# A change to a kernel

A Trainium2 kernel in Tile. Each change is traced through the code before it is run; then its result is given, and at the end why.

## The inputs

From the reference program:

~~~python
kernel_name = 'mk_gnn_resnorm_d1_gnn_r8_220b8f'
_drawn_inputs = setup_inputs
def setup_inputs(seed: int=0):
    np.random.seed(seed)
    _w = jnp.asarray
    def _rec_inputs():
        import jax
        import jax.numpy as jnp
        _gk = jax.random.key(seed)
        x = -0.0005121 + 1.001 * jax.random.normal(jax.random.fold_in(_gk, 1), (6250, 64), jnp.float32)
        _s = jax.random.randint(jax.random.fold_in(_gk, 2), (100000,), 0, 6250, jnp.int32)
        _d = jax.random.randint(jax.random.fold_in(_gk, 3), (100000,), 0, 6250, jnp.int32)
        _loop = jnp.arange(6250, dtype=jnp.int32)
        src = jnp.concatenate([_s, _d, _loop])
        dst = jnp.concatenate([_d, _s, _loop])
        _o = jnp.argsort(dst, stable=True)
        src = src[_o]
        dst = dst[_o]
        edge_attr_64 = -8.16379e-05 + 0.999858 * jax.random.normal(jax.random.fold_in(_gk, 11), (206250, 64), jnp.float32)
        return (x, src, dst, edge_attr_64)
    x, src, dst, edge_attr_64 = _rec_inputs()
    def _L0_gnn_setup():
        import jax, jax.numpy as jnp
        import numpy as np
        N = 6250
        EG = 200000
        IN = 64
        OUT = 64
        H = 4
        D = OUT // H
        key = jax.random.key(seed)
        ks = jax.random.split(key, 12)
        s = 1.0 / np.sqrt(IN)
        return {'x': jax.random.normal(ks[0], (N, IN), jnp.float32), 'edge_attr': jax.random.normal(ks[1], (EG, IN), jnp.float32), 'edge_index': jax.random.randint(ks[2], (2, EG), 0, N, jnp.int32), 'Wq': jax.random.uniform(ks[3], (OUT, IN), jnp.float32, -s, s), 'bq': jax.random.uniform(ks[4], (OUT,), jnp.float32, -s, s), 'Wk': jax.random.uniform(ks[5], (OUT, IN), jnp.float32, -s, s), 'bk': jax.random.uniform(ks[6], (OUT,), jnp.float32, -s, s), 'We': jax.random.uniform(ks[7], (OUT, IN), jnp.float32, -s, s), 'be': jax.random.uniform(ks[8], (OUT,), jnp.float32, -s, s), 'Wv': jax.random.uniform(ks[9], (OUT, IN), jnp.float32, -s, s), 'bv': jax.random.uniform(ks[10], (OUT,), jnp.float32, -s, s)}
    _L0_gnn_all = _L0_gnn_setup()
    _L0_gnn_in = {k: v for k, v in _L0_gnn_all.items() if k in ('Wq', 'bq', 'Wk', 'bk', 'We', 'be', 'Wv', 'bv')}
    del _L0_gnn_all
    return {'x': x, 'src': src, 'dst': dst, 'edge_attr_64': edge_attr_64, 'L0_gnn_Wq': _L0_gnn_in['Wq'], 'L0_gnn_bq': _L0_gnn_in['bq'], 'L0_gnn_Wk': _L0_gnn_in['Wk'], 'L0_gnn_bk': _L0_gnn_in['bk'], 'L0_gnn_We': _L0_gnn_in['We'], 'L0_gnn_be': _L0_gnn_in['be'], 'L0_gnn_Wv': _L0_gnn_in['Wv'], 'L0_gnn_bv': _L0_gnn_in['bv']}
def setup_inputs(seed=0):
    import zlib
    import numpy as np
    out = dict(_drawn_inputs(seed))
    spreads = {}
    factors = {'L0_gnn_bq': 2.919}
    for name, (base, spread) in spreads.items():
        noise = np.random.default_rng([zlib.crc32(name.encode()), seed]).standard_normal(out[name].shape)
        drawn = base * np.exp(spread * noise) if base else spread * noise
        out[name] = jnp.asarray(drawn.astype(out[name].dtype))
    for name, factor in factors.items():
        out[name] = (out[name] * factor).astype(out[name].dtype)
    return out
~~~

## The kernel

This version passes the check below.

~~~python
from contextlib import ExitStack
import concourse.bass as bass
import concourse.tile as tile
from concourse import mybir
from concourse._compat import with_exitstack
F32 = mybir.dt.float32
BF16 = mybir.dt.bfloat16
I32 = mybir.dt.int32
AF = mybir.ActivationFunctionType
OP = mybir.AluOpType
AX = mybir.AxisListType
P = 128
N = 6250
C = 64
H = 4
D = C // H
E = 206250
T = -(-E // P)
G = 8
NG = -(-T // G)
STEPS = [(g, 2) for g in range(0, NG - 8, 2)] + [(g, 1) for g in range(NG - 8, NG)]
NS = len(STEPS)
NR2 = 112
ONES = NS - 8
LG = 2
RG = 16
NB = 50
NR = P * NB
RING = 8
STEP = 31
SLACK = 27
BATCHES = 16, 32, 47
KEYS = 26 * 8
W = 42
CB = 10
KVB = 5
XG = 4
TB = 4
PAD = N
SPARE = N + 1
TABLES = 4
BIG = N // P
REST = N - BIG * P
def tiles_of(g):
    return min(G, T - g * G)
def tiles_in(s):
    return sum(tiles_of(g) for g in groups_of(s))
def groups_of(s):
    return range(STEPS[s][0], STEPS[s][0] + STEPS[s][1])
AHEAD = 3
BATCH = 4
FIRST = 2 * AHEAD + 1
LAST = (NG - FIRST + 1) // 4
CUTS = 0, 4, 7, 10, 13, 16, 19, 22, 25
MOST = 4
PIECES = (0, 1), (2, 3), (4, 5), (6, 7)
def place_of(g):
    s = max(s for s in range(NS) if STEPS[s][0] <= g)
    return s, (g - STEPS[s][0]) * G
def is_picked(g, j):
    return g % 2 == 1 and FIRST <= g < FIRST + 4 * LAST and j >= tiles_of(g) - 2
def about_where(g):
    return STEP * g + g // 32
def layer_norm(nc, pool, acc, p, b):
    mean = pool.tile([P, b], F32, name="mean")[:p]
    nc.vector.tensor_reduce(mean, acc, axis=AX.X, op=OP.add)
    nc.vector.tensor_scalar(mean, mean, 1.0 / C, None, op0=OP.mult)
    nc.vector.tensor_sub(acc, acc, mean[:, :, None].to_broadcast([p, b, C]))
    sq = pool.tile([P, b, C], F32, name="sq")[:p]
    nc.scalar.activation(sq, acc, AF.Square)
    var = pool.tile([P, b], F32, name="var")[:p]
    nc.vector.tensor_reduce(var, sq, axis=AX.X, op=OP.add)
    nc.vector.tensor_scalar(var, var, 1.0 / C, 1e-5, op0=OP.mult, op1=OP.add)
    nc.scalar.activation(var, var, AF.Sqrt)
    nc.vector.reciprocal(var, var)
    nc.vector.tensor_mul(acc, acc, var[:, :, None].to_broadcast([p, b, C]))
@with_exitstack
def tile_gnn(ctx: ExitStack, tc: tile.TileContext, x, xT, wT, bias, beT, weT, eT, src, src_rows, dst,
             dst_rows, out):
    nc = tc.nc
    consts = ctx.enter_context(tc.tile_pool(name="consts", bufs=1))
    dram = ctx.enter_context(tc.tile_pool(name="dram", bufs=1, space=bass.MemoryType.DRAM))
    ctx.enter_context(tc.manual_schedule())
    kv_tab = dram.tile([NR, 2 * C], F32, name="kv_tab")
    q3_tab = dram.tile([NR, 3 * C], BF16, name="q3_tab")
    key_tab = dram.tile([NR2, 2 * G * P], BF16, name="key_tab")
    kv_v = kv_tab.rearrange("(p b) c -> p b c", p=P)
    q3_v = q3_tab.rearrange("(p b) (i c) -> p b i c", p=P, i=3)
    src_i = consts.tile([P, T], I32, name="src_i")
    dst_i = consts.tile([P, T], I32, name="dst_i")
    kvs = [consts.tile([P, 2 * G, 2 * C], F32, name=f"kv{i}") for i in range(KVB)]
    def kv_of(g):
        s = max(s for s in range(NS) if STEPS[s][0] <= g)
        j = (g - STEPS[s][0]) * G
        return kvs[s % KVB][:, j:j + G, :]
    diff = consts.tile([P, P], I32, name="diff")
    nc.gpsimd.iota(diff, pattern=[[1, P]], base=0, channel_multiplier=-1)
    row_i = consts.tile([P, 1], I32, name="row_i")
    nc.gpsimd.iota(row_i, pattern=[[0, 1]], base=0, channel_multiplier=1)
    ident = consts.tile([P, P], F32, name="ident")
    ident_b = consts.tile([P, P], BF16, name="ident_b")
    row = consts.tile([P, 1], F32, name="row")
    row3 = consts.tile([P, 1], F32, name="row3")
    from_row = consts.tile([P, 1], F32, name="from_row")
    upper = consts.tile([P, 1], F32, name="upper")
    half_b = consts.tile([P, 1], BF16, name="half_b")
    row_b = consts.tile([P, 1], BF16, name="row_b")
    minus_row3 = consts.tile([P, 1], F32, name="minus_row3")
    one_p = consts.tile([P, 1], F32, name="one_p")
    ones_b = consts.tile([3, P], BF16, name="ones_b")
    key = consts.tile([P, T, 2], BF16, name="key")
    key_i = consts.tile([P, KEYS], I32, name="key_i")
    base = consts.tile([2, NR2], I32, name="base")
    above = consts.tile([P, 7, 32], F32, name="above")
    below = consts.tile([P, 7, 32], F32, name="below")
    n_wide = consts.tile([1, 1], I32, name="n_wide")
    we_sb = consts.tile([P, 2 * C], F32, name="we_sb")
    be_p = consts.tile([3, G, C], BF16, name="be_p")
    wkv = consts.tile([P, 2, 2 * C], F32, name="wkv")
    w2 = consts.tile([P, 2 * C], F32, name="w2")
    bkv_p = consts.tile([3, 2, 2 * C], BF16, name="bkv_p")
    parts = consts.tile([P, NB // 2, 3, 2, C], BF16, name="parts")
    be_col = consts.tile([P, 1], F32, name="be_col")
    acc = consts.tile([P, RING, C], F32, name="acc")
    loads = ctx.enter_context(tc.tile_pool(name="loads", bufs=4))
    windows = ctx.enter_context(tc.tile_pool(name="windows", bufs=8))
    B = BIG + 1
    y = consts.tile([P, B, C], F32, name="y")
    y_flat = y.rearrange("p b c -> p (b c)")
    early = y_flat.bitcast(BF16)
    early_to = [early[:3 * W, k * G * P:(k + 1) * G * P].rearrange("p (j e) -> p j e", j=G) for k in range(4)]
    early_from = early[:, 4 * G * P:4 * G * P + BATCH * P]
    early_odd = y_flat[:, 2 * G * P + BATCH * P // 2:][:, :BATCH * P].bitcast(I32)
    ET, QW, at = {}, {}, {}
    SRC, FROM, ODD, KB, TO = ({} for _ in range(5))
    def fetch_edges(q):
        lo, hi = q * LG * G // 2, min((q + 1) * LG * G, T) // 2
        et = loads.tile([P, LG * G // 2, P], F32, name="et")
        nc.sync.dma_start(et[:, :hi - lo, :], eT[:, lo:hi, :])
        for g in range(q * LG, min((q + 1) * LG, NG)):
            ET[g] = et[:, (g % LG) * G // 2:(g % LG + 1) * G // 2, :]
    def fetch_queries(g):
        if g % RG == 0:
            for i in range(2):
                _, vs = nc.values_load_multi_w_load_instructions(
                    base[i:i + 1, g // 2:(g + RG) // 2], engines=[mybir.EngineType.SP], min_val=0,
                    max_val=N, skip_runtime_bounds_check_because="the least of some destinations")
                for k, v in enumerate(vs):
                    at[g + 2 * k + i] = v
        QW[g] = windows.tile([3 * W, C], BF16, name="qw")
        nc.sync.dma_start(QW[g], q3_tab[bass.ds(at[g], W), :].rearrange("n (i c) -> (n i) c", i=3))
    def fetch_sources(m, pool):
        if m < LAST:
            SRC[m] = pool.tile([P, BATCH * P], I32, name="srcs")
            nc.sync.dma_start(SRC[m], src_rows[m:m + 1, :].to_broadcast([P, BATCH * P]))
    def sources(m, from_, odd):
        if m < LAST:
            FROM[m], ODD[m] = from_, odd
            nc.scalar.activation(FROM[m], SRC[m], AF.Identity, bias=from_row, scale=0.5)
            nc.vector.tensor_scalar(ODD[m], SRC.pop(m), 1, None, op0=OP.bitwise_and)
    def fetch_keys(g, pool):
        n = tiles_of(g) * P
        KB[g] = pool.tile([3 * W, G * P], BF16, name="kb", bufs=4)
        nc.sync.dma_start(KB[g][:, :n], key_tab[g // 2:g // 2 + 1, g % 2 * G * P:][:, :n]
                          .to_broadcast([3 * W, n]))
    def onehot_rows(g, to):
        n = tiles_of(g)
        TO[g] = to
        nc.scalar.activation(TO[g][:, :n, :],
                             KB.pop(g)[:, :n * P].rearrange("p (j e) -> p j e", j=n),
                             AF.Square, bias=minus_row3[:3 * W])
    def onehot_rows_rest(g):
        n = tiles_of(g)
        nc.scalar.activation(TO[g][:, :n, :], TO[g][:, :n, :], AF.Relu, bias=one_p[:3 * W],
                             scale=-1.0)
    def keys(t0):
        n = min(KEYS, T - t0)
        nc.vector.tensor_scalar(key_i[:, :n], dst_i[:, t0:t0 + n], P - 1, None, op0=OP.bitwise_and)
        nc.vector.tensor_copy(key[:, t0:t0 + n], key_i[:, :n, None].to_broadcast([P, n, 2]))
    with tc.tile_pool(name="nodes", bufs=1) as nodes, \
            tc.tile_pool(name="chunks", bufs=2) as chunks, \
            tc.tile_pool(name="npsum", bufs=4, space=bass.MemoryType.PSUM) as npsum:
        nc.vector.memset(acc, 0.0)
        about_i = nodes.tile([NG // 2, 2], I32, name="about_i")
        nc.gpsimd.iota(about_i, pattern=[[STEP, 2]], base=0, channel_multiplier=2 * STEP)
        from_i = nodes.tile([P, 7, 32], I32, name="from_i")
        nc.gpsimd.iota(from_i, pattern=[[32 * STEP + 1, 7], [STEP, 32]], base=P - SLACK,
                       channel_multiplier=0)
        over_i = nodes.tile([P, 6], I32, name="over_i")
        nc.gpsimd.iota(over_i, pattern=[[-16, 6]], base=-16, channel_multiplier=1)
        three_i = nodes.tile([P, W], I32, name="three_i")
        nc.gpsimd.iota(three_i, pattern=[[-3, W]], base=-3, channel_multiplier=1)
        src_x = nodes.tile([P, XG * G], I32, name="src_x")
        nc.scalar.dma_start(src_x, src[:, :XG * G])
        w_sb = nodes.tile([C + 1, 3 * C], F32, name="w_sb")
        nc.sync.dma_start(w_sb[:C, :], wT)
        nc.sync.dma_start(w_sb[C:C + 1, :], bias)
        tables = ExitStack()
        tab = tables.enter_context(tc.tile_pool(name="tables", bufs=1))
        xT_sb = tab.tile([C + 1, NR], F32, name="xT_sb")
        rows_i = tab.tile([NR2, 2, G * P], I32, name="rows_i")
        key_rows = tab.tile([NR2, 2, G * P], BF16, name="key_rows")
        for i in range(NB // CB):
            s = slice(i * CB * P, (i + 1) * CB * P)
            (nc.scalar, nc.sync)[i % 2].dma_start(xT_sb[:C, s], xT[:, s])
            nc.vector.memset(xT_sb[C:C + 1, s], 1.0)
            if i == 0:
                nc.vector.tensor_scalar(w_sb[:, :C], w_sb[:, :C], 1.0 / D ** 0.5, None, op0=OP.mult)
        nc.vector.memset(wkv, 0.0)
        for i in range(2):
            nc.sync.dma_start(wkv[i * C:(i + 1) * C, i, :], wT[:, :2 * C])
        bkv_all = nodes.tile([P, 2 * C], F32, name="bkv_all")
        nc.sync.dma_start(bkv_all, bias[:, :2 * C].to_broadcast([P, 2 * C]))
        bkv_sb = nodes.tile([3, 2 * C], F32, name="bkv_sb")
        nc.sync.dma_start(bkv_sb, bias[:, :2 * C].to_broadcast([3, 2 * C]))
        be_sb = nodes.tile([3, C], F32, name="be_sb")
        nc.sync.dma_start(be_sb, beT.to_broadcast([3, C]))
        for i in range(2):
            nc.sync.dma_start(be_col[i * C:(i + 1) * C, :], beT.rearrange("o c -> c o"))
        nc.vector.memset(we_sb, 0.0)
        nc.sync.dma_start(we_sb[:C, :C], weT)
        nc.sync.dma_start(we_sb[C:, C:], weT)
        x_rows = kvs[KVB - 1].rearrange("p t (u c) -> p (t u) c", u=2)
        XS = [x_rows[:, g * G:(g + 1) * G, :] for g in range(XG)]
        for g in range(XG):
            for j in range(G):
                nc.gpsimd.indirect_dma_start(
                    out=XS[g][:, j, :], out_offset=None, in_=x[:, :],
                    in_offset=bass.IndirectOffsetOnAxis(ap=src_x[:, g * G + j:g * G + j + 1], axis=0))
        nc.vector.tensor_scalar(ident, diff, 0.0, None, op0=OP.is_equal)
        nc.vector.tensor_copy(ident_b, ident)
        nc.vector.tensor_copy(row, row_i)
        about = nodes.tile([NG // 2, 2], F32, name="about")
        nc.vector.tensor_copy(about, about_i)
        over = nodes.tile([P, 6], F32, name="over")
        nc.vector.tensor_scalar(over, over_i, -0.5, None, op0=OP.is_gt)
        more32 = nodes.tile([P, 1], F32, name="more32")
        nc.vector.tensor_reduce(more32, over, axis=AX.X, op=OP.add)
        nc.vector.tensor_scalar(about, about, more32[:NG // 2], None, op0=OP.add)
        three = nodes.tile([P, W], F32, name="three")
        nc.vector.tensor_scalar(three, three_i, -0.5, None, op0=OP.is_gt)
        nc.vector.tensor_reduce(row3, three, axis=AX.X, op=OP.add)
        nc.vector.tensor_scalar(row3, row3, 3.0, None, op0=OP.mult)
        nc.vector.tensor_scalar(minus_row3, row3, -1.0, None, op0=OP.mult)
        nc.vector.tensor_scalar(from_row, row, -float(NB // 2), P + 0.75, op0=OP.mult, op1=OP.add)
        nc.vector.tensor_scalar(upper, row, C - 0.5, None, op0=OP.is_gt)
        nc.vector.tensor_copy(row_b, row_i)
        nc.vector.tensor_scalar(row_i, row_i, 1, None, op0=OP.arith_shift_right)
        nc.vector.tensor_scalar(half_b, row_i, P + 1.0, None, op0=OP.add)
        nc.vector.memset(one_p, 1.0)
        nc.vector.memset(ones_b, 1.0)
        def three_parts(out_, values, n, times):
            part = nodes.tile([3, n], BF16, name="part", bufs=2)
            mask = nodes.tile([3, 1], F32, name="mask", bufs=2)
            cut = nodes.tile([3, n], F32, name="cut", bufs=2)
            nc.vector.memset(cut, 0.0)
            for i in range(3):
                nc.vector.tensor_copy(part, values)
                nc.vector.tensor_scalar(mask, row[:3], float(i), None, op0=OP.is_equal)
                nc.vector.scalar_tensor_tensor(cut, part, mask, cut, op0=OP.mult, op1=OP.add)
                if i < 2:
                    nc.vector.tensor_sub(values, values, part)
            nc.vector.tensor_copy(out_, cut[:, None, :].to_broadcast([3, times, n]))
        def weights():
            nc.vector.tensor_scalar(wkv[:, :, :C], wkv[:, :, :C], 1.0 / D ** 0.5, None, op0=OP.mult)
            nc.vector.tensor_scalar(bkv_all[:, :C], bkv_all[:, :C], 1.0 / D ** 0.5, None, op0=OP.mult)
            nc.vector.tensor_add(w2, wkv[:, 0], wkv[:, 1])
            nc.vector.tensor_scalar(bkv_sb[:, :C], bkv_sb[:, :C], 1.0 / D ** 0.5, None, op0=OP.mult)
        most = nodes.tile([NR2, 2], F32, name="most")
        least = nodes.tile([NR2, 2], F32, name="least")
        def destinations():
            turned = npsum.tile([2, NR2], F32, name="ps")
            nc.tensor.transpose(turned, least, ident[:NR2, :NR2])
            nc.vector.tensor_copy(base, turned)
            nc.vector.tensor_sub(most, most, least)
            nc.vector.tensor_scalar(most, most, W - 0.5, None, op0=OP.is_gt)
            off = nodes.tile([NG // 2, 2], F32, name="off")
            nc.vector.tensor_sub(about, least[:NG // 2], about)
            nc.vector.tensor_scalar(off, about, SLACK + 0.5, None, op0=OP.is_gt)
            nc.vector.tensor_add(most[:NG // 2], most[:NG // 2], off)
            nc.vector.tensor_scalar(off, about, -SLACK - 0.5, None, op0=OP.is_lt)
            nc.vector.tensor_add(most[:NG // 2], most[:NG // 2], off)
            wide = nodes.tile([NR2, 1], F32, name="wide")
            nc.vector.tensor_reduce(wide, most, axis=AX.X, op=OP.add)
            one = nodes.tile([NR2, 1], F32, name="one")
            nc.vector.memset(one, 1.0)
            for i in range(2):
                nc.vector.tensor_scalar(key_rows[:, i], rows_i[:, i], least[:, i:i + 1], 3.0,
                                        op0=OP.subtract, op1=OP.mult)
            nc.sync.dma_start(key_tab, key_rows.rearrange("p i e -> p (i e)"))
            return wide, one
        def masks():
            nc.vector.tensor_scalar(from_i, from_i, P - 1, None, op0=OP.bitwise_and)
            from_f = nodes.tile([P, 7, 32], F32, name="from_f")
            nc.vector.tensor_copy(from_f, from_i)
            nc.vector.tensor_scalar(above, from_f, row, None, op0=OP.is_le)
            nc.vector.tensor_scalar(below, from_f, row, None, op0=OP.is_gt)
        q3 = nodes.tile([P, NB, 3, C], BF16, name="q3")
        late = []
        def rest_of_q():
            q, two = late.pop(0)
            nc.scalar.activation(q3[:, two, 1], q, AF.Copy)
            nc.vector.tensor_sub(q3[:, two, 2], q, q3[:, two, 1])
        for i in range(NB // CB):
            bs = slice(i * CB, (i + 1) * CB)
            kv_sb = chunks.tile([P, CB, 2 * C], F32, name="kv_sb")
            for b in range(0, CB, 2):
                two = slice(i * CB + b, i * CB + b + 2)
                ps = npsum.tile([P, 2, 3 * C], F32, name="ps")
                for u in range(2):
                    c0 = (i * CB + b + u) * P
                    nc.tensor.matmul(ps[:, u, :], xT_sb[:, c0:c0 + P], w_sb, start=True, stop=True)
                nc.scalar.activation(kv_sb[:, b:b + 2, :], ps[:, :, :2 * C], AF.Copy)
                q = ps[:, :, 2 * C:]
                nc.scalar.activation(q3[:, two, 0], q, AF.Copy)
                nc.vector.tensor_sub(q, q, q3[:, two, 0])
                late.append((q, two))
                if len(late) > 1:
                    rest_of_q()
                if i == 3 and b == 0:
                    nc.vector.tensor_reduce(most, rows_i, axis=AX.X, op=OP.max)
                if i == 3 and b == 6:
                    nc.vector.tensor_reduce(least, rows_i, axis=AX.X, op=OP.min)
            nc.sync.dma_start(kv_v[:, bs, :], kv_sb)
            if i == 0:
                nc.sync.dma_start(rows_i, dst_rows)
            if i == 2:
                nc.sync.dma_start(src_i, src)
                nc.sync.dma_start(dst_i, dst)
        rest_of_q()
        wide, one = destinations()
        pw = npsum.tile([1, 1], F32, name="ps")
        nc.tensor.matmul(pw, wide, one, start=True, stop=True)
        nc.vector.tensor_copy(n_wide, pw)
        tables.close()
        later = ExitStack()
        late_pool = later.enter_context(tc.tile_pool(name="later", bufs=1))
        x_nodes = late_pool.tile([P, NB, C], F32, name="x_nodes")
        nc.vector.memset(x_nodes[3 * P // 4:], 0.0)
        nc.sync.dma_start(q3_v, q3)
        for g in range(4):
            fetch_keys(g, late_pool)
        nc.sync.dma_start(x_nodes[:N // NB], x.rearrange("(p b) c -> p b c", b=NB))
        fetch_sources(0, late_pool)
        weights()
        for q in range(2):
            fetch_edges(q)
        for g in range(4):
            fetch_queries(g)
        for b in range(RING):
            nc.sync.dma_start(acc[:, b, :], x[b * P:(b + 1) * P, :])
        def x_turned(g, h):
            tp = npsum.tile([P, 2, P], F32, name="tp", bufs=2)
            for u in range(2):
                j = 4 * h + 2 * u
                nc.tensor.transpose(tp[:, u, :], XS[g][:, j:j + 2, :].rearrange("p j c -> p (j c)"),
                                    ident)
            xe = nodes.tile([P, 2, P], F32, name="xe", bufs=2)
            nc.scalar.activation(xe, tp, AF.Copy)
            return xe
        def first_kv(g, h, xe):
            pv = npsum.tile([P, 4, 2 * C], F32, name="pv", bufs=2)
            for u in range(2):
                nc.tensor.matmul(pv[:, 2 * u:2 * u + 2, :], xe[:, u, :], wkv, start=True, stop=True)
            nc.vector.tensor_add(kv_of(g)[:, 4 * h:4 * h + 4, :], pv,
                                 bkv_all[:, None, :].to_broadcast([P, 4, 2 * C]))
        def parts_of_x(i, part):
            us = slice(i * 5, (i + 1) * 5)
            xu = x_nodes.rearrange("p (u t) c -> p u t c", t=2)[:, us]
            if part == 2:
                nc.vector.tensor_sub(parts[:, us, 2], xu, parts[:, us, 1])
            else:
                nc.scalar.activation(parts[:, us, part], xu, AF.Copy)
                if part == 0:
                    nc.vector.tensor_sub(xu, xu, parts[:, us, 0])
        order = [(g, h) for g in range(XG) for h in range(2)]
        xe = x_turned(*order[0])
        for i, gh in enumerate(order):
            following = x_turned(*order[i + 1]) if i + 1 < len(order) else None
            first_kv(*gh, xe)
            xe = following
            if i % 2 == 0:
                onehot_rows(i // 2, early_to[i // 2])
                onehot_rows_rest(i // 2)
            if i == 1:
                sources(0, early_from, early_odd)
                keys(0)
            if i < 5:
                parts_of_x(i, 0)
            if 1 <= i < 6:
                parts_of_x(i - 1, 1)
            if 2 <= i < 7:
                parts_of_x(i - 2, 2)
        three_parts(be_p, be_sb, C, G)
        three_parts(bkv_p, bkv_sb, 2 * C, 2)
        masks()
        later.close()
    def edge_values(pe, et, n):
        nc.tensor.matmul(pe[:, :n, :], ones_b, be_p[:, :n, :], start=True, stop=False,
                         skip_group_check=True)
        for u in range(n // 2):
            nc.tensor.matmul(pe[:, 2 * u:2 * u + 2, :], et[:, u, :], we_sb, start=False,
                             stop=u == n // 2 - 1, skip_group_check=True)
    def gather_kv(g, j):
        t = g * G + j
        return nc.gpsimd.indirect_dma_start(
            out=kv_of(g)[:, j, :], out_offset=None, in_=kv_tab[:, :],
            in_offset=bass.IndirectOffsetOnAxis(ap=src_i[:, t:t + 1], axis=0))
    for g in range(XG, 2 * KVB):
        for j in range(G):
            if not is_picked(g, j):
                gather_kv(g, j)
    rv = nc.values_load(n_wide[0:1, 0:1], min_val=0, max_val=NR2 * 4)
    with tc.If(rv == 0) as branch:
        with tc.tile_pool(name="work", bufs=2) as work, \
                tc.tile_pool(name="accp", bufs=1) as accp, \
                tc.tile_pool(name="fixed", bufs=1, space=bass.MemoryType.PSUM) as fixed, \
                tc.tile_pool(name="psum", bufs=1, space=bass.MemoryType.PSUM) as psum:
            OH, OF, EB, TERM, MSG, SCORE, HOT = ({} for _ in range(7))
            still = fixed.tile([P, 4 * P], F32, name="still")
            col = still[:, :C].bitcast(BF16)
            block2 = still[:, C:C + NB].bitcast(BF16).rearrange("p (b c) -> p b c", c=2)
            nc.tensor.transpose(col, row_b[:, 0:1].to_broadcast([P, P]), ident_b)
            nc.tensor.transpose(still[:, C:C + NB].bitcast(BF16), half_b[:2 * NB].to_broadcast([2 * NB, P]),
                                ident_b[:2 * NB, :2 * NB])
            room = fixed.tile([P, 4 * P], F32, name="room")
            pa = room[:, :C]
            rooms = room[:, 4 * C:].rearrange("p (j c) -> p j c", j=2)
            px = [fixed.tile([P, 4 * P], F32, name=f"pick{k}") for k in range(2)]
            xs = [accp.tile([P, 4 * P], F32, name=f"x{k}") for k in range(2)]
            ee = fixed.tile([P, G // 2, P], F32, name="ee")
            qq = fixed.tile([P, G // 2, P], F32, name="qq")
            qe = [fixed.tile([P, G, C], F32, name=f"qe{k}") for k in range(2)]
            def pairs(ap):
                return ap.rearrange("p (a b) -> p a b", b=2)
            def from_odd():
                return (work.tile([P, BATCH * P], BF16, name="from"),
                        work.tile([P, BATCH * P], I32, name="odd"))
            def pieces(g):
                return [(g // 4, c) for c in PIECES[g % 4]] if 0 <= g < 4 * LAST else []
            def hots(m, c):
                lo, hi = CUTS[c], CUTS[c + 1]
                HOT[m, c] = work.tile([P, MOST, BATCH * P], BF16, name="hot", bufs=4)
                shape = [P, hi - lo, BATCH * P // 2, 2]
                nc.vector.tensor_tensor(
                    HOT[m, c][:, :hi - lo].rearrange("p b (a c) -> p b a c", c=2),
                    pairs(FROM[m])[:, None].to_broadcast(shape),
                    block2[:, lo:hi, None, :].to_broadcast(shape), op=OP.is_equal)
            def picks(todo):
                for mc in todo:
                    m, c = mc
                    for u in range(CUTS[c], CUTS[c + 1]):
                        for k in range(3):
                            product(px[m % 2], parts[:, u, k].rearrange("p t c -> p (t c)"),
                                             HOT[mc][:, u - CUTS[c], :], start=u == 0 and k == 0,
                                             stop=u == NB // 2 - 1 and k == 2)
                for mc in todo:
                    HOT.pop(mc)
            def picked(m):
                nc.vector.scalar_tensor_tensor(xs[m % 2], ODD.pop(m), upper, px[m % 2], op0=OP.is_equal,
                                               op1=OP.mult)
            def picked_kv(m, i):
                product(rooms, ones_b, bkv_p, start=True, stop=False, skip_group_check=True)
                for j in range(2):
                    product(rooms[:, j], xs[m % 2][:, (2 * i + j) * P:(2 * i + j + 1) * P], w2,
                                     start=False, stop=j == 1, skip_group_check=True)
            def place_kv(m, i):
                g = FIRST + 4 * m + 2 * i
                n = tiles_of(g)
                nc.scalar.activation(kv_of(g)[:, n - 2:n, :], rooms, AF.Copy)
            def lots(s):
                some = []
                for g in groups_of(s):
                    js = [j for j in range(tiles_of(g)) if not is_picked(g, j)]
                    some += [(g, js[:len(js) // 2]), (g, js[len(js) // 2:])]
                return some
            mark = []
            def product(*aps, **kw):
                mark.append(nc.tensor.matmul(*aps, **kw))
            def behind(ins, other):
                tc.add_manual_dep(ins.ins, other.ins.name, mybir.DependencyInfo(
                    mybir.DependencyClass.Sync, mybir.DependencyReason.DATA), reason="lots")
            def gather(lot):
                (g, js), after = lot
                for j in js:
                    ins = gather_kv(g, j)
                    if j == js[0]:
                        behind(ins, after)
            def edges(g):
                n = tiles_of(g) // 2
                product(ee[:, :n, :], we_sb, ET[g][:, :n, :], start=True, stop=True)
            def biased(g):
                n = tiles_of(g) // 2
                EB[g] = work.tile([P, G // 2, P], F32, name="eb")
                nc.scalar.activation(EB[g][:, :n], ee[:, :n], AF.Identity, bias=be_col)
            def queries(g):
                n = tiles_of(g)
                for u in range(2):
                    product(qq[u * C:(u + 1) * C, :n // 2, :], QW[g], TO[g][:, u:n:2, :],
                                     start=True, stop=True)
            def terms(g):
                n = tiles_of(g) // 2
                TERM[g] = work.tile([P, G // 2, P], F32, name="term")
                nc.vector.tensor_mul(TERM[g][:, :n], EB.pop(g)[:, :n], qq[:, :n])
            def turn(g):
                for u in range(tiles_of(g) // 2):
                    nc.tensor.transpose(qe[g % 2][:, 2 * u:2 * u + 2, :].rearrange("p j c -> p (j c)"),
                                        TERM[g][:, u, :], ident)
            def onehot_edges(s):
                n, t0 = tiles_in(s), STEPS[s][0] * G
                OH[s] = work.tile([P, 2 * G, P], BF16, name="of")
                shape = [P, n, P // 2, 2]
                nc.vector.tensor_tensor(OH[s].rearrange("p t (a c) -> p t a c", c=2)[:, :n],
                                        pairs(col)[:, None].to_broadcast(shape),
                                        key[:, t0:t0 + n, None, :].to_broadcast(shape),
                                        op=OP.is_equal)
            def products(g):
                n = tiles_of(g)
                prod = work.tile([P, G, C], F32, name="prod", bufs=1)
                nc.vector.tensor_mul(prod[:, :n, :], kv_of(g)[:, :n, :C], qe[g % 2][:, :n, :])
                SCORE[g] = work.tile([P, G, H], F32, name="score", bufs=3)
                score = SCORE[g][:, :n]
                nc.vector.tensor_reduce(score, prod[:, :n, :].rearrange("p g (h d) -> p g h d", h=H),
                                        axis=AX.X, op=OP.add)
                nc.vector.tensor_scalar(score, score, -5.0, 5.0, op0=OP.max, op1=OP.min)
            def weigh(g):
                score = SCORE[g][:, :tiles_of(g)]
                nc.scalar.activation(score, score, AF.Exp)
            def message(g):
                s, k = place_of(g)
                if k == 0:
                    MSG[s] = work.tile([P, 2 * G, C], F32, name="msg")
                n = tiles_of(g)
                nc.vector.tensor_mul(MSG[s][:, k:k + n, :].rearrange("p g (h d) -> p g h d", h=H),
                                     kv_of(g)[:, :n, C:].rearrange("p g (h d) -> p g h d", h=H),
                                     SCORE[g][:, :n, :, None].to_broadcast([P, n, H, D]))
            def widen(s):
                n = tiles_in(s)
                if s <= ONES:
                    OF[s] = work.tile([P, 2 * G, P], F32, name="off", bufs=1)
                else:
                    OF[s] = OF[ONES][:, (s - ONES) % 2 * G:][:, :G]
                nc.scalar.activation(OF[s][:, :n, :], OH.pop(s)[:, :n, :], AF.Copy)
            def pa_of(s):
                return {NS - 3: px[0][:, :C], NS - 2: px[1][:, :C]}.get(s, pa)
            def sums(s, between=None):
                n = tiles_in(s)
                for j in range(n):
                    if j == n // 2 and between is not None:
                        between.append(mark[-1])
                    product(pa_of(s), OF[s][:, j, :], MSG[s][:, j, :], start=j == 0, stop=j == n - 1,
                                     skip_group_check=True)
            def mask_of(mask, s):
                g = STEPS[s][0]
                return mask[:, g // 32, g % 32:g % 32 + 1]
            def first_row(s):
                return about_where(STEPS[s][0]) - SLACK
            def add(s):
                b = first_row(s) // P
                for k, mask in ((b, above), (b + 1, below)):
                    if 0 <= k < BIG + 1:
                        slot = acc[:, k % RING]
                        nc.vector.scalar_tensor_tensor(slot, pa_of(s), mask_of(mask, s), slot,
                                                       op0=OP.mult, op1=OP.add)
            stats = accp.tile([P, B, 2], F32, name="stats")
            rstd = accp.tile([P, B], F32, name="rstd")
            due = {b: min([s for s in range(NS) if first_row(s) >= (b + 1) * P] + [NS])
                   for b in range(B)}
            assert due[B - 3] <= NS - 4 and due[B - 2] < NS and first_row(NS - 1) // P == B - 1
            assert BATCHES[-1] == B - 2
            def close(b):
                slot = acc[:, b % RING]
                nc.vector.tensor_copy(y[:, b, :], slot)
                if b + RING < B:
                    n = P if b + RING < BIG else REST
                    nc.sync.dma_start(slot[:n], x[(b + RING) * P:(b + RING) * P + n, :])
            def spreads(b):
                six = work.tile([P, 6], F32, name="six")
                nc.vector.bn_stats(six, y[:, b, :])
                nc.vector.bn_aggr(stats[:, b, :], six)
            def roots(lo, hi):
                nc.vector.tensor_scalar(rstd[:, lo:hi], stats[:, lo:hi, 1], 1e-5, None, op0=OP.add)
                nc.scalar.activation(rstd[:, lo:hi], rstd[:, lo:hi], AF.Sqrt)
            def scales(lo, hi):
                nc.vector.reciprocal(rstd[:, lo:hi], rstd[:, lo:hi])
            def norm(b):
                nc.vector.tensor_scalar(y[:, b, :], y[:, b, :], stats[:, b, 0:1], rstd[:, b:b + 1],
                                        op0=OP.subtract, op1=OP.mult)
                n = P if b < BIG else REST
                nc.sync.dma_start(out[b * P:b * P + n, :], y[:n, b, :])
            def last_add(s):
                nc.vector.scalar_tensor_tensor(y[:, B - 1, :], pa, mask_of(above, s), y[:, B - 1, :],
                                               op0=OP.mult, op1=OP.add)
            closed, scaled, normed = 0, 0, 0
            step_of = {g: s for s in range(NS) for g in groups_of(s)}
            ends = {groups_of(s)[-1]: s for s in range(NS)}
            fetch_sources(1, work)
            for g in range(4, 6):
                fetch_keys(g, work)
            fetch_edges(2)
            for g in range(2):
                edges(g)
                biased(g)
                queries(g)
                terms(g)
            turn(0)
            edges(2)
            biased(2)
            for mc in pieces(0):
                hots(*mc)
            for g in range(NG + 1):
                now, before = g < NG, g > 0
                i, m = g % 4, g // 4
                todo, ahead = pieces(g), pieces(g + 1)
                first, second, third, going, where = None, None, None, [], []
                if now and g >= 2:
                    s = step_of[g]
                    going = lots(s + KVB - 1) if s + KVB - 1 < NS else []
                    if g == groups_of(s)[0]:
                        going = going[:2]
                        first, second = going or (None, None)
                    else:
                        going = going[2:]
                        second, third = going or (None, None)
                if g % LG == 0 and g + 3 * LG < NG:
                    fetch_edges(g // LG + 3)
                if i == 0 and m:
                    fetch_sources(m + 1, work)
                if g + 4 < NG:
                    fetch_queries(g + 4)
                if g + 6 < NG:
                    fetch_keys(g + 6, work)
                done = ends.get(g - 3)
                if NG - 2 <= g < NG:
                    message(g - 1)
                if g == NG - 1:
                    add(NS - 4)
                    add(NS - 3)
                if now:
                    products(g)
                for mc in ahead[:1]:
                    hots(*mc)
                if done is not None and g < NG - 1:
                    add(done)
                if i == 0 and 0 < m <= LAST:
                    picked(m - 1)
                if first is not None:
                    where.append(mark[-1])
                if g + 3 < NG:
                    edges(g + 3)
                if i in (1, 3) and 4 <= g < 4 * LAST + 4:
                    picked_kv(m - 1, i // 2)
                picks(todo)
                if second is not None:
                    where.append(mark[-1])
                if g + 1 < NG:
                    turn(g + 1)
                if g + 2 < NG:
                    queries(g + 2)
                if g - 2 in ends and g < NG - 1:
                    sums(ends[g - 2], third and where)
                if g == NG - 2:
                    sums(NS - 3)
                if g == NG - 1:
                    sums(NS - 2)
                if i in (0, 2) and 6 <= g < 4 * LAST + 6:
                    place_kv((g - 6) // 4, (g - 6) % 4 // 2)
                if g + 4 < NG:
                    onehot_rows(g + 4, work.tile([3 * W, G, P], BF16, name="to", bufs=4))
                    onehot_rows_rest(g + 4)
                if NG - 3 <= g < NG:
                    widen(ends[g])
                if now:
                    weigh(g)
                else:
                    add(NS - 2)
                if g - 1 in ends and g - 1 < NG - 3:
                    widen(ends[g - 1])
                if g + 3 < NG:
                    biased(g + 3)
                if i == 2 and g < 4 * LAST:
                    sources(m + 1, *from_odd())
                if before and not NG - 2 <= g < NG:
                    message(g - 1)
                for lot in zip(going, where):
                    gather(lot)
                for h in ([g] if g < NG - 3 else []) + ([g + 1] if NG - 4 <= g < NG - 1 else []):
                    if h not in ends:
                        continue
                    s = ends[h]
                    t0 = STEPS[s][0] * G
                    for t in range(t0, t0 + tiles_in(s)):
                        if t and t % KEYS == 0:
                            keys(t)
                    onehot_edges(s)
                for mc in ahead[1:]:
                    hots(*mc)
                if g + 2 < NG:
                    terms(g + 2)
                if done is not None:
                    while closed < B - 2 and due[closed] <= done + 1:
                        close(closed)
                        spreads(closed)
                        closed += 1
                    if closed in BATCHES and closed > scaled:
                        roots(scaled, closed)
                        scales(scaled, closed)
                        scaled = closed
                    for _ in range(3):
                        if normed < scaled:
                            norm(normed)
                            normed += 1
            sums(NS - 1)
            close(B - 2)
            spreads(B - 2)
            assert normed == B - 2
            roots(B - 2, B - 1)
            close(B - 1)
            last_add(NS - 1)
            spreads(B - 1)
            roots(B - 1, B)
            scales(B - 2, B - 1)
            norm(B - 2)
            scales(B - 1, B)
            norm(B - 1)
    with branch.Else():
        sums = [dram.tile([NR, C], F32, name=f"sums{i}") for i in range(TABLES)]
        with tc.tile_pool(name="gconsts", bufs=1) as gc, \
                tc.tile_pool(name="gloads", bufs=3) as loads, \
                tc.tile_pool(name="ggath", bufs=3) as gath, \
                tc.tile_pool(name="gwork", bufs=1) as work, \
                tc.tile_pool(name="gpsum", bufs=2, space=bass.MemoryType.PSUM) as psum:
            zeros = gc.tile([P, CB * C], F32, name="zeros")
            nc.vector.memset(zeros, 0.0)
            for s in sums:
                for i in range(0, NB, CB):
                    nc.scalar.dma_start(s.rearrange("(p n) c -> p (n c)", p=P)[:, i * C:(i + CB) * C],
                                        zeros)
            q_tab = dram.tile([NR, C], F32, name="q_tab")
            q_sb = gc.tile([P, NB, C], F32, name="q_sb")
            parts = gc.tile([P, NB, 3, C], BF16, name="parts")
            nc.sync.dma_start(parts, q3_v)
            nc.vector.tensor_add(q_sb, parts[:, :, 1], parts[:, :, 2])
            nc.vector.tensor_add(q_sb, q_sb, parts[:, :, 0])
            nc.sync.dma_start(q_tab.rearrange("(p b) c -> p b c", p=P), q_sb)
            upto = gc.tile([P, P], F32, name="upto")
            nc.vector.tensor_scalar(upto, diff, 0.0, None, op0=OP.is_le)
            spare = gc.tile([P, 1], F32, name="spare")
            nc.vector.tensor_scalar(spare, row, float(SPARE), None, op0=OP.add)
            dst_f = gc.tile([P, T], F32, name="dst_f")
            nc.vector.tensor_copy(dst_f, dst_i)
            dst_s = gc.tile([P, T], F32, name="dst_s")
            nc.vector.tensor_scalar(dst_s, dst_f, spare, None, op0=OP.subtract)
            ET, Q, AGG, IDX = {}, {}, {}, {}
            def load(g):
                n = tiles_of(g) // 2
                ET[g] = loads.tile([P, G // 2, P], F32, name="get")
                nc.sync.dma_start(ET[g][:, :n, :], eT[:, g * G // 2:g * G // 2 + n, :])
            def gather(g, j):
                if j == 0:
                    Q[g] = gath.tile([P, G, C], F32, name="gq")
                t = g * G + j
                if g >= 2 * KVB or is_picked(g, j):
                    gather_kv(g, j)
                nc.gpsimd.indirect_dma_start(
                    out=Q[g][:, j, :], out_offset=None, in_=q_tab[:, :],
                    in_offset=bass.IndirectOffsetOnAxis(ap=dst_i[:, t:t + 1], axis=0))
            def scatter(g, j):
                nc.gpsimd.indirect_dma_start(
                    out=sums[(g * G + j) % TABLES][:, :],
                    out_offset=bass.IndirectOffsetOnAxis(ap=IDX[g][:, j:j + 1], axis=0),
                    in_=AGG[g][:, j, :], in_offset=None, compute_op=OP.add)
            def compute(g):
                n = tiles_of(g)
                t0 = g * G
                same = work.tile([P, G, P], F32, name="same")
                count = work.tile([P, G], F32, name="count")
                for b in range(n // 4):
                    pb = psum.tile([P, 4, P], F32, name="gpb")
                    for i in range(4):
                        t = t0 + 4 * b + i
                        nc.tensor.transpose(pb[:, i, :], dst_f[:, t:t + 1].to_broadcast([P, P]), ident)
                    for i in range(4):
                        j = 4 * b + i
                        nc.vector.scalar_tensor_tensor(
                            same[:, j, :], pb[:, i, :], dst_f[:, t0 + j:t0 + j + 1], upto,
                            op0=OP.is_equal, op1=OP.mult, accum_out=count[:, j:j + 1])
                rows = work.tile([P, G], F32, name="rows")
                nc.vector.scalar_tensor_tensor(rows[:, :n], count[:, :n], 1.0, dst_s[:, t0:t0 + n],
                                               op0=OP.is_equal, op1=OP.mult)
                IDX[g] = work.tile([P, G], I32, name="idx", bufs=3)
                nc.vector.tensor_scalar(IDX[g][:, :n], rows[:, :n], spare, None, op0=OP.add)
                pe = psum.tile([P, G, C], F32, name="gpe")
                edge_values(pe, ET[g], n)
                prod = work.tile([P, G, C], F32, name="gprod")
                nc.vector.tensor_mul(prod[:, :n, :], kv_of(g)[:, :n, :C], Q[g][:, :n, :])
                nc.vector.tensor_mul(prod[:, :n, :], prod[:, :n, :], pe[:, :n, :])
                score = work.tile([P, G, H], F32, name="gscore")
                nc.vector.tensor_reduce(score[:, :n, :],
                                        prod[:, :n, :].rearrange("p g (h d) -> p g h d", h=H),
                                        axis=AX.X, op=OP.add)
                nc.vector.tensor_scalar(score[:, :n, :], score[:, :n, :], -5.0, 5.0,
                                        op0=OP.max, op1=OP.min)
                nc.scalar.activation(score[:, :n, :], score[:, :n, :], AF.Exp)
                AGG[g] = work.tile([P, G, C], F32, name="agg", bufs=2)
                msg = work.tile([P, G, C], F32, name="gmsg")
                nc.vector.tensor_mul(msg[:, :n, :].rearrange("p g (h d) -> p g h d", h=H),
                                     kv_of(g)[:, :n, C:].rearrange("p g (h d) -> p g h d", h=H),
                                     score[:, :n, :, None].to_broadcast([P, n, H, D]))
                pa = psum.tile([P, G, C], F32, name="gpa")
                for j in range(n):
                    nc.tensor.matmul(pa[:, j, :], same[:, j, :], msg[:, j, :], start=True, stop=True)
                nc.scalar.activation(AGG[g][:, :n, :], pa[:, :n, :], AF.Copy)
            for g in range(2):
                load(g)
                for j in range(tiles_of(g)):
                    gather(g, j)
            for g in range(NG + 1):
                if g + 2 < NG:
                    load(g + 2)
                if g < NG:
                    compute(g)
                for j in range(G):
                    if g + 2 < NG and j < tiles_of(g + 2):
                        gather(g + 2, j)
                    if g and j < tiles_of(g - 1):
                        scatter(g - 1, j)
        with tc.tile_pool(name="last", bufs=1) as last:
            B = BIG + 1
            def both(move, side, ap):
                move(side[:, :BIG, :], ap[:P * BIG, :].rearrange("(p n) c -> p n c", p=P))
                move(side[:REST, BIG, :], ap[P * BIG:N, :])
            acc = last.tile([P, B, C], F32, name="gacc")
            nc.vector.memset(acc[:, BIG, :], 0.0)
            both(nc.sync.dma_start, acc, x)
            for i, s in enumerate(sums):
                part = last.tile([P, B, C], F32, name="part", bufs=2)
                nc.vector.memset(part[:, BIG, :], 0.0)
                both((nc.sync, nc.scalar)[i % 2].dma_start, part, s)
                nc.vector.tensor_add(acc, acc, part)
            layer_norm(nc, last, acc, P, B)
            nc.sync.dma_start(out[:P * BIG, :].rearrange("(p n) c -> p n c", p=P), acc[:, :BIG, :])
            nc.sync.dma_start(out[P * BIG:N, :], acc[:REST, BIG, :])
def kernel(x, src, dst, edge_attr_64, L0_gnn_Wq, L0_gnn_bq, L0_gnn_Wk, L0_gnn_bk,
           L0_gnn_We, L0_gnn_be, L0_gnn_Wv, L0_gnn_bv):
    import numpy as np
    import concourse.bacc as bacc
    from concourse.bass_utils import run_bass_kernel_spmd
    def padded(a, n, value=0):
        a = np.asarray(a)
        return np.concatenate([a, np.full((n - a.shape[0], *a.shape[1:]), value, a.dtype)])
    def whole(a):
        return np.ascontiguousarray(np.asarray(a))
    x = whole(x)
    edges = padded(edge_attr_64, P * T).reshape(T // 2, 2, P, C)
    arrays = {
        "in_x": x,
        "in_xT": whole(padded(x, NR).reshape(P, NB, C).transpose(2, 1, 0)).reshape(C, NR),
        "in_wT": whole(np.concatenate([np.asarray(w).T for w in (L0_gnn_Wk, L0_gnn_Wv, L0_gnn_Wq)], 1)),
        "in_bias": np.concatenate([np.asarray(b) for b in (L0_gnn_bk, L0_gnn_bv, L0_gnn_bq)])[None],
        "in_be": whole(L0_gnn_be)[None],
        "in_weT": whole(np.asarray(L0_gnn_We).T),
        "in_eT": whole(edges.transpose(1, 3, 0, 2)).reshape(P, T // 2, P),
        "in_src": whole(padded(src, P * T).reshape(T, P).T),
        "in_src_rows": padded(src, P * T).reshape(T, P)[
            [g * G + tiles_of(g) - 2 + j for g in range(FIRST, FIRST + 4 * LAST, 2) for j in range(2)]]
            .reshape(LAST, BATCH * P),
        "in_dst": whole(padded(dst, P * T, PAD).reshape(T, P).T),
        "in_dst_rows": padded(dst, NR2 * 2 * G * P, PAD).reshape(NR2, 2, G * P),
    }
    nc = bacc.Bacc("TRN2", target_bir_lowering=False, num_devices=1)
    args = [nc.dram_tensor(n, a.shape, mybir.dt.from_np(a.dtype), kind="ExternalInput").ap()
            for n, a in arrays.items()]
    args.append(nc.dram_tensor("out", (N, C), F32, kind="ExternalOutput").ap())
    with tile.TileContext(nc) as tc:
        tile_gnn(tc, *args)
    return run_bass_kernel_spmd(nc, [arrays], core_ids=[0]).results[0]["out"]
~~~

## The check

Each version is built for the chip and then run in the instruction-level simulator with its race detector on. The run must end, and the outputs must be finite and agree with the reference within bounds. A version can fail by a data race, a semaphore race, a deadlock, NaN or inf, wrong values, a read of memory that it has not written, or a refusal by the build. The simulator fills memory that was never written with NaN and refuses most reads of bytes that still belong to an earlier tile. Tile gives a tile its slot at its first write; tiles of one tag take their slots in the order in which the code first writes them, while other ready work may be reordered; a deadlock over slots is found when the kernel is built.

## Change 1, to the kernel above

~~~diff
--- before.py
+++ after.py
@@ -536,10 +536,10 @@
                                      SCORE[g][:, :n, :, None].to_broadcast([P, n, H, D]))
             def widen(s):
                 n = tiles_in(s)
-                if s <= ONES:
-                    OF[s] = work.tile([P, 2 * G, P], F32, name="off", bufs=1)
+                if s <= ONES or (s - ONES) % 2 == 0:
+                    OF[s] = work.tile([P, 2 * G, P], F32, name="off")
                 else:
-                    OF[s] = OF[ONES][:, (s - ONES) % 2 * G:][:, :G]
+                    OF[s] = OF[s - 1][:, G:]
                 nc.scalar.activation(OF[s][:, :n, :], OH.pop(s)[:, :n, :], AF.Copy)
             def pa_of(s):
                 return {NS - 3: px[0][:, :C], NS - 2: px[1][:, :C]}.get(s, pa)
@@ -631,16 +631,21 @@
                 if g + 6 < NG:
                     fetch_keys(g + 6, work)
                 done = ends.get(g - 3)
-                if NG - 2 <= g < NG:
+                if g == NG - 3:
                     message(g - 1)
+                if NG - 3 <= g < NG - 1:
+                    add(done)
+                if now:
+                    products(g)
+                if NG - 3 <= g < NG:
+                    weigh(g)
+                    message(g)
                 if g == NG - 1:
                     add(NS - 4)
                     add(NS - 3)
-                if now:
-                    products(g)
                 for mc in ahead[:1]:
                     hots(*mc)
-                if done is not None and g < NG - 1:
+                if done is not None and g < NG - 3:
                     add(done)
                 if i == 0 and 0 < m <= LAST:
                     picked(m - 1)
@@ -659,28 +664,24 @@
                     queries(g + 2)
                 if g - 2 in ends and g < NG - 1:
                     sums(ends[g - 2], third and where)
-                if g == NG - 2:
-                    sums(NS - 3)
-                if g == NG - 1:
-                    sums(NS - 2)
+                if g in (NG - 2, NG - 1):
+                    sums(ends[g - 1])
                 if i in (0, 2) and 6 <= g < 4 * LAST + 6:
                     place_kv((g - 6) // 4, (g - 6) % 4 // 2)
                 if g + 4 < NG:
                     onehot_rows(g + 4, work.tile([3 * W, G, P], BF16, name="to", bufs=4))
                     onehot_rows_rest(g + 4)
-                if NG - 3 <= g < NG:
-                    widen(ends[g])
-                if now:
+                if g < NG - 3:
                     weigh(g)
-                else:
+                if g == NG:
                     add(NS - 2)
-                if g - 1 in ends and g - 1 < NG - 3:
+                if g - 1 in ends and g - 1 < NG - 4:
                     widen(ends[g - 1])
                 if g + 3 < NG:
                     biased(g + 3)
                 if i == 2 and g < 4 * LAST:
                     sources(m + 1, *from_odd())
-                if before and not NG - 2 <= g < NG:
+                if 0 < g < NG - 3:
                     message(g - 1)
                 for lot in zip(going, where):
                     gather(lot)
@@ -693,6 +694,8 @@
                         if t and t % KEYS == 0:
                             keys(t)
                     onehot_edges(s)
+                    if h >= NG - 4:
+                        widen(s)
                 for mc in ahead[1:]:
                     hots(*mc)
                 if g + 2 < NG:
~~~

### Trace

1. The diff, in order.
 - `widen`: tag `off` goes from `bufs=1` to the pool's 2. Steps past `ONES` pair up as `OF[s - 1][:, G:]`.
 - Tail of the loop: `message(g - 1)` now stands at the top only for g = NG-3. `add(done)` moves before `products` for two trips. `weigh(g)` and `message(g)` follow `products` directly in the last three groups.
 - `add(done)` later in the trip is limited to g < NG-3.
 - `sums(NS-3)` and `sums(NS-2)` become `sums(ends[g - 1])`.
 - The late `weigh`, `widen` and `message` guards shrink, and `widen(s)` follows `onehot_edges(s)` for h >= NG-4.
 - Touched: tags `off`, `of`, `msg` and `score`, and PSUM `pa`, `px[0]`, `px[1]`.

2. Constants. T = 1612, NG = 202, `tiles_of(201)` = 4. There are 97 double steps and 8 single ones, so NS = 105 and ONES = 97. Single steps 97..104 are groups 194..201.

3. Is there SBUF space for the second `off` slot (16·128·4 = 8192 bytes per partition)? Sizes are rounded to 32 bytes.
 - consts: src_i, dst_i and key 19344; kvs 40960; diff, ident and ident_b 1280; nine small columns plus n_wide and be_col 352; ones_b 256; key_i 832; base 448; above and below 1792; we_sb and w2 1024; be_p 1024; wkv 1024; bkv_p 512; parts 19200; acc 2048; y 12544. That makes nominally 102640, recounted below.
 - loads 4·4096 = 16384; windows 8·128 = 1024; accp 4096 + 416 + 224 = 4736.
 - work before: from 2048, odd 4096, hot 16384, eb 4096, term 4096, of 8192, prod 2048, score 384, msg 8192, off 8192, six 64, kb 8192, to 8192, srcs 4096 = 78272.

4. Correction of the small columns in step 3: row_i, row, row3, from_row, upper, half_b, row_b, minus_row3, one_p, n_wide and be_col are 11·32 = 352, as written, and the lines do add to 102640. The total before is 102640 + 16384 + 1024 + 4736 + 78272 = 203056, and 211248 after. The Trainium skill's SBUF page gives 224 KiB less 16 KiB of descriptor scratch, about 208 KiB. It fits with about 1,600 bytes over. `nodes` is closed by then, and the Else pools are a separate scope.

5. `OF` slots. Allocations run ..., 95, 96, 97, 99, 101, 103 over two slots.
 - Middle trip: double step s is widened at trip 2s+2 and summed at 2s+3. The slot two steps back is already summed.
 - 97 is widened at g=195 over step 95 (summed at 193). 98 at 196 goes into `OF[97][:, 8:]`. 99 at 197 goes over 96 (summed at 195). 100 at 198 is the upper half of 99.
 - At g=198 the h loop gives h = 198 and 199, so 101 and 102 are widened. 101 goes over 97/98, summed at 196 and 197.
 - At g=199, h = 200: 103 goes over 99/100, whose sums are at 198 and earlier in 199. At g=200, 104 takes `OF[103][:, 8:]`, with n = 4.
 Each step is widened exactly once: the guard `g - 1 < NG - 4` ends with group 197, and `h >= NG - 4` starts with 198. The view source `OF[s-1]` exists each time.

6. `OH` has two slots. At g=198 the order is widen 100, onehot 101, widen 101, onehot 102, widen 102. At most two are live, and `keys(t)` still precedes `onehot_edges`.

7. Is any message, exp or add missed or doubled?
 - weigh: g < 199 late, 199..201 early; each once.
 - message: 197 at the bottom of 198; 198 at the top of 199; 199, 200 and 201 in their own trips, after their `weigh`. `products(g)` writes `SCORE[g]` before both, and score has three slots.
 - add: 98 at g=198, 99 at 199, 100 at 200, 101 and 102 at 201, 103 at 202, 104 by `last_add`. Each once.
 - sums: 100 at 199; 101 and 102 at 200; 103 at 201; 104 after the loop. Unchanged in effect.

8. `pa` reuse. add(99) at the top of 199 comes before sums(100), add(100) at the top of 200 before sums(101), and add(101) at 201 before sums(104). Steps 102 and 103 go to `px[0]` and `px[1]`, last read by `picked(48)` at g=196 and by `picked(47)` earlier. `picked_kv(48,1)` at g=199 shares the bank of `pa`, but it follows add(99) and precedes sums(100), whose first matmul has `start=True`. `place_kv(48,1)` at g=200 reads rooms after sums(101), which clears bits, not data, as the Trainium skill's PSUM page states. Group 201's tiles are placed before products(201).

9. `msg` has two slots. MSG[101] at the top of 199 needs sums(99), which is in trip 198. MSG[102] in message(199) needs the release of MSG[100], whose reader sums(100) is written later in trip 199. Likewise MSG[103] in message(200) precedes sums(101) of trip 200. MSG[104] at 201 needs sums(102), already in 200. Is this a deadlock?

10. Follow what sums(100) needs. It reads OF[100] (widened at 198) and MSG[100] (message(197), bottom of 198). It overwrites `pa` after add(99), which now stands before message(199) on VectorE. TensorE before it has picked_kv(48,1) (xs from 196), turn(200) (terms(200) at 198; `qe[0]` last read by products(198)) and queries(201) (TO from 197; `qq` read by terms(200) at 198). None needs VectorE work after message(199). ScalarE needs only weigh(199) first.

11. For message(200): sums(101) needs OF[101] (198), MSG[101] (top of 199) and add(100) (top of 200). turn(201) needs terms(201), at the bottom of 199. No cycle follows, even if each engine keeps its order. VectorE holds the message until TensorE has summed. The moved `add(done)` is what opens it; had it remained after `message`, sums would wait on an add behind the blocked message. What `manual_schedule` does with a first write standing before the releasing read in program order is not printed, so a doubt remains there.

12. Closing rows: `close` still tests `due[closed] <= done + 1`, and all adds up to `done` are issued by then (99 at 199, 100 at 200, 101 and 102 at 201). `close(B - 2)` follows add(103).

13. KV reuse: the last gather is at g=197 for step 104 into `kvs[4]`, after message(196) as before. The early messages read 198..201 with no later gather.

14. Weighing. No wrong value, stale read or unordered access came out. The riskiest new access is the first write of MSG[102] ahead of sums(100) in the text; the early `add(done)` closes it. Second is the space, about 1,600 bytes under the limit. Residual risk is a build deadlock or refusal; the forecast is a pass.

Verdict before the run: it passes the check (chance of passing: 76 in 100).

### Result

The version passed the check. It also gave the right result on a Trainium2 chip.

## Why change 1 passed

A near version deadlocked:

~~~text
DeadlockException: Deadlock detected!
Tile msg_18332 (needed by I-18333, InstTensorTensor from kernel.py::534) is waiting for a slot of tag 'msg' (without tag= or offset=, a tile's tag is its name) of pool 'work' (bufs=2); all of that tag's slots are held by msg_18307, msg_18324.
If the tiles on a line above must be live at the same time, raise bufs= for their tag or give some of them another tag.
  line 876, in kernel: with tile.TileContext(nc) as tc:
~~~

From that version to this one:

~~~diff
--- before.py
+++ after.py
@@ -634,4 +634,6 @@
                 if g == NG - 3:
                     message(g - 1)
+                if NG - 3 <= g < NG - 1:
+                    add(done)
                 if now:
                     products(g)
@@ -644,5 +646,5 @@
                 for mc in ahead[:1]:
                     hots(*mc)
-                if done is not None and g < NG - 1:
+                if done is not None and g < NG - 3:
                     add(done)
                 if i == 0 and 0 < m <= LAST:
~~~

The weak place is trip g = 199. There `message(g)` now first-writes `MSG[102]` while the two slots of `msg` hold `MSG[100]` and `MSG[101]`. `MSG[100]` is freed only by `sums(100)`, written later in the same trip. `sums(100)` accumulates into `pa`, which `add(99)` must read first. The lines that keep it right are `if NG - 3 <= g < NG - 1:` and `add(done)`, placed ahead of `message(g)`: `sums(100)` then needs nothing that stands behind the blocked VectorE multiply. Trip 200 repeats the pattern with `MSG[103]`, `sums(101)` and `add(100)`.

The near version had `if done is not None and g < NG - 1:` below `message`, so `add(99)` sat behind it. The message shows the result: `msg_18332` waits on `msg_18307` and `msg_18324`. The holders are likely steps 100 and 101. Counting tiles and instructions from `msg_18324` through `products(199)` and `weigh(199)` reaches 18332.

In the kernel before the change, `message(199)` stood in trip 200, after `sums(100)` of trip 199. The deciding rule, that a tile waits for a free slot of its tag, comes from the message; the operation order comes from the code.

The trace in hindsight. The forecast was right. Steps 9 to 11 decided it: they found the `MSG[102]` wait on `sums(100)`, then showed that the moved `add(done)` frees `pa` first. Step 11 also predicted the near version's deadlock. One figure proves false: step 3 says that sizes are rounded to 32 bytes, yet its 19344 counts `src_i`, `dst_i` and `key` at 6448 bytes each, where rounding gives 6464. The totals of step 4 are therefore 48 bytes short, and the margin in steps 4 and 14 is that much too large: the sum is 203104 before and 211296 after, about 1,500 bytes under the limit of about 208 KiB, so the conclusion that it fits stands. The doubt left in step 11, about a first write standing before the releasing read under `manual_schedule`, is settled for this build: it is accepted when the releasing reader needs nothing behind the waiting write. Step 11 leaned on unprinted builder behaviour, and said so.

To carry over. When a tile's first write moves ahead of the read that frees its slot, follow everything that read needs, PSUM reuse included, and check that none of it stands behind the waiting write on the same engine.
